# A change to a kernel

A Trainium2 kernel in raw Bass. Each change is traced through the code before it is run; then its result is given, and at the end why.

## The inputs

From the reference program:

~~~python
kernel_name = 'mk_prb_d2_jaxref_r8_79d5a0'
~~~

The reference program's inputs, by name, type and shape:

~~~text
L0_attn_hidden_states: float32 [1, 1024, 512]
L0_attn_Wq: float32 [512, 512]
L0_attn_Wkv: float32 [512, 32]
L0_attn_Wo: float32 [512, 512]
L0_ffn_qweight: int32 [8, 512, 16]
L0_ffn_lut4: float32 [512, 16]
L0_ffn_lut8: float32 [512, 256]
L0_ffn_bias: float32 [512]
L1_attn_wq: float32 [4096, 512]
L1_attn_wk: float32 [1024, 512]
L1_attn_wv: float32 [1024, 512]
L1_attn_wo: float32 [512, 4096]
L1_ffn_gate_w: float32 [1376, 512]
L1_ffn_up_w: float32 [1376, 512]
L1_ffn_down_w: float32 [512, 1376]
L1_ffn_gate_a: float32 [16, 512]
L1_ffn_gate_b: float32 [1376, 16]
L1_ffn_up_a: float32 [16, 512]
L1_ffn_up_b: float32 [1376, 16]
L1_ffn_down_a: float32 [16, 1376]
L1_ffn_down_b: float32 [512, 16]
~~~

## The kernel

This version passes the check below. Parts that the changes do not touch are left out, as marked.

~~~python
from contextlib import ExitStack
import concourse.bass as bass
from concourse import mybir
ALU = mybir.AluOpType
ACT = mybir.ActivationFunctionType
AX = mybir.AxisListType
F32 = mybir.dt.float32
F32R = mybir.dt.float32r
BF16 = mybir.dt.bfloat16
I32 = mybir.dt.int32
P = 128
S, D = 1024, 512
ST, DT, BLK = S // P, D // P, 512
NB = S // BLK
EARLY = 6
EPS = 1e-5
H0, HD0 = 32, 16
# ... lines 18 to 28 stand in the diff
FH, RANK = 1376, 16
FT = -(-FH // P)
FLAST = FH - (FT - 1) * P
RS, RROWS = 32, 96
BEGIN = 2 * P
class Count:
    def __init__(self, sem):
        self.sem, self.n = sem, 0
    def inc(self, ins, by=1):
        ins.then_inc(self.sem, by)
        self.n += by
        return self.n
def products(pe, out, left, right, first, last):
    (lh, ll), (rh, rl) = left, right
    pe.matmul(out, lh, rh, start=first, stop=False)
    pe.matmul(out, lh, rl, start=False, stop=False)
    return pe.matmul(out, ll, rh, start=False, stop=last)
def build(nc, a):
    ctx = ExitStack()
    with ctx:
        def sb(name, shape, dt):
            return ctx.enter_context(nc.sbuf_tensor(name, shape, dt))
        keep = {
            "resid": sb("resid", [P, ST, D], F32),
            "xth": sb("xth", [P, DT, S], F32R),
            "xtl": sb("xtl", [P, DT, S], F32R),
            "identf": sb("identf", [P, P], F32),
# ... lines 56 to 65 left out
class Norm:
    def __init__(self, nc, ctx, keep, name, xn, bank):
        def sb(n, shape, dt=F32):
            return ctx.enter_context(nc.sbuf_tensor(name + n, shape, dt))
        def sem(n):
            return ctx.enter_context(nc.semaphore(name + n))
        self.x, self.xn, self.bank = keep["resid"], xn, bank
        self.xth, self.xtl, self.identf = keep["xth"], keep["xtl"], keep["identf"]
# ... lines 74 to 76 left out
        self.step = sem("norm_step")
        self.veps_ready, self.sd_ready = sem("veps_ready"), sem("sd_ready")
        self.xn_ready, self.turned = sem("xn_ready"), sem("turned")
        self.high_ready, self.low_ready = sem("high_ready"), sem("low_ready")
    def vector(self, nc, dve, arrived, meanwhile=lambda: None):
        step = Count(self.step)
        for st in range(ST):
# ... lines 84 to 86 left out
        for st in range(ST):
# ... lines 88 to 109 left out
        for st in range(ST):
# ... lines 111 to 116 left out
    def tensor(self, nc, pe, tiles):
        for st in tiles:
            pe.wait_ge(self.xn_ready, st + 1)
            for c in range(DT):
                last = nc.tensor.transpose(self.bank(st)[:, c * P:(c + 1) * P], self.xn[:, st, c * P:(c + 1) * P], self.identf[:])
            last.then_inc(self.turned, 1)
# ... lines 123 to 126 left out
        for st in range(ST):
# ... lines 128 to 130 left out
def tri(t):
    return P * t * (t + 1) // 2
# ... lines 133 to 140 left out
def layer0(nc, a, keep):
    ctx = ExitStack()
    with ctx:
        def sb(name, shape, dt=F32):
            return ctx.enter_context(nc.sbuf_tensor(name, shape, dt))
        def sem(name):
            return ctx.enter_context(nc.semaphore(name))
        resid, xth, xtl = keep["resid"], keep["xth"], keep["xtl"]
        identf, identb, masku = keep["identf"], keep["identb"], keep["masku"]
        ps = ctx.enter_context(nc.psum_tensor("ps0", [P, 8, 512], F32))
        def bank(b):
            return ps[:, b % 8, :]
        xn = sb("xn0", [P, ST, D])
        bits = xn[:, 0:DT, :].rearrange("p c n -> p (c n)").bitcast(I32)
        woraw = xn[:, DT:2 * DT, :]
        norm = Norm(nc, ctx, keep, "l0_", xn, bank)
        esq, enorm, maskf, masks = sb("esq", [P, ST]), sb("enorm", [P, ST]), sb("maskf", [P, 1]), sb("masks", [P, ST], I32)
        flag = sb("flag", [1, 1], I32)
        credit = sb("credit", [1, 1])
        qstack = sb("qstack", [P, H0, S], BF16)
        kstack = sb("kstack", [P, tri(ST)], BF16)
        wqh, wql = sb("wqh", [P, DT, D], F32R), sb("wql", [P, DT, D], F32R)
        wlh, wll = wqh, wql
        wl = sb("wl", [P, DT, D])
        vaug = sb("vaug", [P, ST, 32])
        negm = sb("negm", [P, 2, H0])
        mrows = sb("mrows", [H0, 3, P], BF16)
        acc_sb, rden = sb("acc_sb", [P, P]), sb("rden", [P, 4])
        biasb = sb("biasb", [P, D])
        mrest = biasb[0:H0, 0:P]
# ... lines 171 to 178 stand in the diff
            wkv = sbe("wkv", [P, DT, 2 * HD0])
# ... lines 180 to 193 stand in the diff
            rbits = rare.enter_context(nc.sbuf_tensor("rbits", [P, DT * D], I32))
            rhot = rare.enter_context(nc.sbuf_tensor("rhot", [P, D], F32))
            rsum = rare.enter_context(nc.sbuf_tensor("rsum", [P, D], F32))
        x_in = [sem(f"x_in{i}") for i in range(4)]
        const_in, wkv_in, wq_in, wo_in = sem("const_in"), sem("wkv_in"), sem("wq_in"), sem("wo_in")
        aux_in, qw_in, lut_in, bias_in = sem("aux_in"), sem("qw_in"), sem("lut_in"), sem("bias_in")
        esq_ready, mask_ready = sem("esq_ready"), sem("mask_ready")
        wk_high, wk_low, wq_high, wq_low, wo_high, wo_low = (sem(n) for n in ("wk_high", "wk_low", "wq_high", "wq_low", "wo_high", "wo_low"))
        k_ps, v_ps, q_ps = sem("k_ps"), sem("v_ps"), sem("q_ps")
# ... lines 203 to 215 stand in the diff
        any_turned, any_step, flag_ready = sem("any_turned"), sem("any_step"), sem("flag_ready")
        rare_step, rare_w, rare_turned, rare_split, rare_y, rare_used = (
# ... lines 218 to 225 stand in the diff
        def m_bank(t, j):
# ... lines 227 to 244 stand in the diff
        def lead(t):
            return min(t + 1, 3 if t >= LATE else 2)
        def place(t, kt, odd):
            return kt % 4 if t >= LATE else (odd * (t + 1) + kt) % 2
        def distance(t, hg, kt):
            return 2 if t < LATE or (isinstance(hg, int) and hg == 0 and kt < 2) else 4
        def groups(eng, t, step):
            step(t, 0, 0, (t, 1, 1))
            with eng.Fori(0, 2) as pair:
                step(t, pair * 2 + 1, 1, (t, pair * 2 + 2, 0))
                step(t, pair * 2 + 2, 0, (t, pair * 2 + 3, 1))
            for hg in range(5, HG0 - 1):
                step(t, hg, hg % 2, (t, hg + 1, 1 - hg % 2))
            step(t, HG0 - 1, 1, (t + 1, 0, 0) if t + 1 < ST else None)
        MORE = 2
        def maxima_beside(t, hg):
            if isinstance(hg, int) and hg >= HG0 - MORE:
                return (t + 2, hg - (HG0 - MORE)) if t + 2 < ST else None
            return (t + 1, hg + MORE) if t + 1 < ST else None
        def turns_maxima(t, hg):
            return isinstance(hg, int) and hg == HG0 - MORE and t + 1 < ST
        @block.sync
        def _(sp):
            for i in range(4):
                sp.dma_start(resid[:, 2 * i:2 * i + 2, :], a["x"].rearrange("(t p) d -> p t d", p=P)[:, 2 * i:2 * i + 2, :]).then_inc(x_in[i], 16)
            sp.dma_start(identf[:], a["identf"]).then_inc(const_in, 16)
            sp.dma_start(identb[:], a["identb"]).then_inc(const_in, 16)
            sp.dma_start(masku[:], a["masku"]).then_inc(const_in, 16)
# ... lines 273 to 283 stand in the diff
            for t in range(ST):
                sp.wait_ge(m_split, 3 * t + 3)
                if t:
                    sp.wait_ge(m_rows, 48 * t)
                for i in range(3):
                    sp.dma_start(qstack[K_ROWS + i:K_ROWS + i + 1, :, t * P:(t + 1) * P], mrows[:, i, :]).then_inc(m_rows, 16)
            sp.wait_ge(head_done, HG0 * ST + 1)
            sp.dma_start(luth, a["lut8"].rearrange("(c p) k -> p c k", p=P)).then_inc(luth_in, 16)
            sp.wait_ge(luth_in, 16)
# ... lines 293 to 346 stand in the diff
                width = (t + 1) * P
                for c0 in range(0, width, 512):
                    w = min(512, width - c0)
                    diag = c0 + w == width
                    pe.matmul(ps[:, b0 + c0 // 512, 0:w], qstack[0:K_ROWS, h, t * P:(t + 1) * P],
                              kstack[0:K_ROWS, tri(t) + c0:tri(t) + c0 + w], start=True, stop=not diag)
# ... lines 353 to 355 left out
            def m_turn(t):
                pe.wait_ge(m_free, H0 * (t + 1) + MCREDIT)
                if t:
                    pe.wait_ge(m_split, 3 * t)
                    pe.wait_ge(head_done, HG0 * t - MORE)
# ... lines 361 to 414 left out
            def turn(t, hg):
                u = hg + (HG0 * t - 1)
                pe.wait_ge(acc_copied, u + 1)
                if not (isinstance(u, int) and u == 0):
                    pe.wait_ge(head_done, u + 1)
                pe.wait_ge(m_split, 3 * min(t + (2 if isinstance(hg, int) and hg >= HG0 - MORE else 1), ST))
# ... lines 421 to 441 stand in the diff
            last.then_inc(wl_turned, 1)
            def turn_att(t):
                pe.wait_ge(head_done, HG0 * ST + 1)
                if t >= 2:
                    pe.wait_ge(att_low, t - 1)
                for c in range(DT):
                    last = nc.tensor.transpose(ps[:, 6 + t % 2, c * P:(c + 1) * P], xn[:, t, c * P:(c + 1) * P], identf[:])
# ... lines 449 to 468 left out
            with pe.If(some > 0):
# ... lines 470 to 475 left out
                for t in range(ST):
                    if t >= 2:
                        pe.wait_ge(rare_used, 2 * t - 2)
                    for c in range(DT):
                        last = products(pe, ps[:, 6 + t % 2, :], (xth[:, c, t * P:(t + 1) * P], xtl[:, c, t * P:(t + 1) * P]),
# ... lines 481 to 483 left out
        def _(act):
            act.wait_ge(wkv_in, 16)
            nc.scalar.activation(wkh[:, :, 0:AUX].rearrange("p c (r d) -> p c r d", r=7),
                                 wkv[:, :, 0:HD0].unsqueeze(2).to_broadcast([P, DT, 7, HD0]), ACT.Copy).then_inc(wk_high, 1)
            nc.scalar.activation(wkh[:, :, AUX:P], wkv[:, :, HD0:2 * HD0], ACT.Copy).then_inc(wk_high, 1)
# ... lines 489 to 530 stand in the diff
                at = place(t, kt, odd)
                if not (isinstance(n, int) and n < 2):
                    act.wait_ge(av_done, n + 1 - distance(t, hg, kt))
                nc.scalar.activation(pt[:, at, :], ps[:, TB[at], :], ACT.Exp).then_inc(exp_done, 1)
            def unit_group(t, hg, odd, following):
# ... lines 536 to 541 left out
                        exponential(nt, nhg, k, nodd)
                act.wait_ge(av_done, unit(t, hg, t + 1))
                if not (t == 0 and isinstance(hg, int) and hg == 0):
                    act.wait_ge(acc_turned, hg + HG0 * t)
                nc.scalar.activation(acc_sb[:], ps[:, ACCB, 0:P], ACT.Copy).then_inc(acc_copied, 1)
# ... lines 547 to 553 stand in the diff
                if t == 1:
                    act.wait_ge(wo_in, 16)
                    for c in range(DT):
                        nc.scalar.activation(woh[:, c, :], woraw[:, c, :], ACT.Copy).then_inc(wo_high, 1)
            act.wait_ge(wl_turned, 1)
            for c in range(DT):
                nc.scalar.activation(wlh[:, c, :], bank(c), ACT.Copy).then_inc(wl_high, 1)
            for t in range(ST):
# ... lines 562 to 564 left out
                nc.scalar.activation(atth[:, t % 2, :, :], bank(6 + t % 2).rearrange("p (c s) -> p c s", c=DT), ACT.Copy).then_inc(att_high, 1)
        @block.vector
        def _(dve):
# ... lines 568 to 572 left out
            def split_wkv():
                dve.wait_ge(wk_high, 2)
                nc.vector.tensor_tensor(wkl[:, :, 0:AUX].rearrange("p c (r d) -> p c r d", r=7),
                                        wkv[:, :, 0:HD0].unsqueeze(2).to_broadcast([P, DT, 7, HD0]),
                                        wkh[:, :, 0:AUX].bitcast(F32).rearrange("p c (r d) -> p c r d", r=7), ALU.subtract).then_inc(wk_low, 1)
                nc.vector.tensor_tensor(wkl[:, :, AUX:P], wkv[:, :, HD0:2 * HD0], wkh[:, :, AUX:P].bitcast(F32), ALU.subtract).then_inc(wk_low, 1)
            norm.vector(nc, dve, lambda e, st: e.wait_ge(x_in[st // 2], 16), split_wkv)
            def parts(src, scale, n, part0, part1, part2):
                dve.wait_ge(kq_part[0], n + 1)
                if n >= 2:
                    dve.wait_ge(kq_part[2], n - 1)
                nc.vector.scalar_tensor_tensor(out=rest[:, n % 2, :], in0=src, scalar=scale, in1=part0,
                                               op0=ALU.mult, op1=ALU.subtract).then_inc(kq_rest, 1)
# ... lines 586 to 661 stand in the diff
                width = (t + 1) * P
                nc.vector.tensor_reduce(negm[:, t % 2, bass.ds(h, 1)], ps[:, m_bank(t, j):m_bank(t, j) + 4 // m_slots(t), :].rearrange("p b c -> p (b c)")[:, 0:width],
                                        AX.X, ALU.max, negate=True).then_inc(m_free, 1)
            def maxima(t, hg, js=range(4)):
                for j in js:
                    head_max(t, hg * 4 + j, j)
            def split_max(t):
# ... lines 669 to 671 left out
                src = ps[0:H0, TURNB, 0:P]
                nc.vector.tensor_copy(mrows[:, 0, :], src).then_inc(m_split, 1)
                dve.wait_ge(m_split, 3 * t + 1)
                nc.vector.tensor_tensor(mrest, src, mrows[:, 0, :], ALU.subtract).then_inc(any_step, 1)
# ... lines 676 to 679 left out
            def normalise(t, hg):
                u = hg + (HG0 * t - 1)
                dve.wait_ge(acc_turned, u + 1)
                src = ps[:, TURNB, 0:P].rearrange("p (h d) -> p h d", h=4)
                nc.vector.reciprocal(rden[:], src[:, :, HD0]).then_inc(norm_step, 1)
                dve.wait_ge(norm_step, u + 1)
                if isinstance(hg, int) and hg == 0:
                    dst = xn[:, t - 1, (H0 - 4) * HD0:H0 * HD0]
                else:
                    dst = xn[:, t, bass.ds(hg * 64 - 64, 64)]
                nc.vector.tensor_tensor(dst.rearrange("p (h d) -> p h d", h=4), src[:, :, 0:HD0],
                                        rden[:].unsqueeze(2).to_broadcast([P, 4, HD0]), ALU.mult).then_inc(head_done, 1)
            dve.wait_ge(xb_ready, ST)
            with dve.Fori(0, HG0) as hg:
                maxima(0, hg)
# ... lines 695 to 700 stand in the diff
                    maxima(*beside, (0,))
                if turns_maxima(t, hg):
                    split_max(t + 1)
                if beside:
# ... lines 705 to 712 stand in the diff
                with dve.Fori(1, 5) as hg:
                    group(t, hg)
                for hg in range(5, HG0):
                    group(t, hg)
            normalise(ST, 0)
            dve.wait_ge(wl_turned, 1)
            for c in range(DT):
                dve.wait_ge(wl_high, c + 1)
                nc.vector.tensor_tensor(wll[:, c, :], bank(c), wlh[:, c, :].bitcast(F32), ALU.subtract).then_inc(wl_low, 1)
# ... lines 722 to 740 left out
            with dve.If(some > 0):
# ... lines 742 to 769 left out
                for c in range(DT):
                    nc.vector.tensor_copy(wlh[:, c, :], bank(c)).then_inc(rare_split, 1)
                    dve.wait_ge(rare_split, 2 * c + 1)
                    nc.vector.tensor_tensor(wll[:, c, :], bank(c), wlh[:, c, :].bitcast(F32), ALU.subtract).then_inc(rare_split, 1)
                for t in range(ST):
# ... lines 775 to 777 left out
                    nc.vector.tensor_tensor(rsum[:], ps[:, 6 + t % 2, :], xn[:, t, :], ALU.add).then_inc(rare_used, 1)
                    dve.wait_ge(rare_used, 2 * t + 1)
                    dve.wait_ge(x1_ready, ST)
                    nc.vector.copy_predicated(resid[:, t, :], masks[:, t:t + 1].to_broadcast([P, D]), rsum[:]).then_inc(rare_used, 1)
                dve.wait_ge(rare_used, 2 * ST)
                for t in range(ST):
                    next_stats(t)
        @block.gpsimd
# ... lines 786 to 817 stand in the diff
PT_RING, W_RING, RAW_RING = 4, 3, 2
AHEAD = 3
NPAIR, NUNIT, NHEADS = len(PAIRS), len(UNITS), 2 * len(PAIRS)
NCHUNK, NFILL = 2 + G1, NB * (2 + G1)
ROT_STEPS = 4 + 9
NTOK = len(PAIRS) // 2
def group_steps(more):
    turns = [("turn", u) for u in range(NUNIT)]
    main = [[] for _ in PAIRS]
    for u, (j, k) in enumerate(UNITS):
# ... lines 828 to 831 left out
    for j in range(NPAIR):
# ... lines 833 to 841 left out
        if more and j >= NPAIR - 2:
            half = NFILL // 2
# ... lines 844 to 875 left out
def layer1(nc, a, keep):
    ctx = ExitStack()
    with ctx:
        def sb(name, shape, dt=F32):
            return ctx.enter_context(nc.sbuf_tensor(name, shape, dt))
        def sem(name):
            return ctx.enter_context(nc.semaphore(name))
        resid, xth, xtl = keep["resid"], keep["xth"], keep["xtl"]
        identf, identb, masku = keep["identf"], keep["identb"], keep["masku"]
        ps = ctx.enter_context(nc.psum_tensor("ps1", [P, 8, 512], F32))
        def bank(b):
            return ps[:, b % 8, :]
# ... lines 888 to 891 left out
        wh, wl = sb("wh", [P, W_RING, BLK], F32R), sb("wl1", [P, W_RING, BLK], F32R)
        woh, wol = sb("woh1", [P, G1, D], F32R), sb("wol1", [P, G1, D], F32R)
# ... lines 894 to 897 left out
        norm = Norm(nc, ctx, keep, "l1_", None, bank)
        with ExitStack() as early:
            norm.xn = early.enter_context(nc.sbuf_tensor("xn1", [P, ST, D], F32))
        with ExitStack() as late:
            def sbl(name, shape, dt=F32):
                return late.enter_context(nc.sbuf_tensor(name, shape, dt))
# ... lines 904 to 914 left out
        bank_filled, high_ready, low_ready, av_unit = sem("bank_filled"), sem("bk_high"), sem("bk_low"), sem("av_unit")
        o_high, o_low, y_added = sem("o_high"), sem("o_low"), sem("y_added")
        next_in = [sem(f"next_in{i}") for i in range(3)]
        k0_init, waited, low_rank_zero = sem("k0_init"), sem("waited"), sem("low_rank_zero")
# ... lines 919 to 937 left out
        def walk(eng, step, lag=0, late_step=None, before_last=lambda: None):
# ... lines 939 to 965 left out
        def _(sp):
            def load(c, g, k):
                r = k % RAW_RING
                src = a["w1"][g, c] if c < NCHUNK else a["wo1"][g, c - NCHUNK]
# ... lines 970 to 979 left out
            def group(g, chunks):
                for k in range(chunks):
                    sp.wait_ge(w_split, g * CHUNKS + (NCHUNK + k - RAW_RING + 1))
                    if k < G1:
                        load(NCHUNK + k, g, k)
                    else:
                        load(k - G1, g + 1, k)
# ... lines 987 to 1118 left out
        def _(act):
# ... lines 1120 to 1151 left out
            def late_step(s, g):
                kind, n = s
                if kind in ("qk", "qknext"):
# ... lines 1155 to 1158 left out
                    src = qk_banks(n)[:, 0:(t + 1) * P] if t else pbuf(n)
# ... lines 1160 to 1164 left out
        def _(dve):
# ... lines 1166 to 1173 left out
            def rope(f, g):
# ... lines 1175 to 1180 left out
                cols = slice(f % NB * BLK, (f % NB + 1) * BLK)
                src = bank(f % 4)
# ... lines 1183 to 1237 left out
        def _(pool):
# ... lines 1239 to 1243 left out
            def rotated(f, gg):
# ... lines 1245 to 1254 left out
                cols = slice(f % NB * BLK, (f % NB + 1) * BLK)
# ... lines 1256 to 1295 left out
def load_chunk(sp, a, raw, j, par, which, n, arrived):
    k = 3 * par + which
    if which < 2:
        name = "gate" if which == 0 else "up"
        src = a[name + "_last"] if n < P else a[name + "_main"][j]
        sp.dma_start(raw[:, k, 0:DT * n], src).then_inc(arrived, 16)
    else:
        src = a["down_main"][j] if n == P else a["down_last"]
        sp.dma_start(raw[0:n, k, :], src).then_inc(arrived, 16)
def gated(nc, a, keep):
    ctx = ExitStack()
    with ctx:
        def sb(name, shape, dt=F32):
            return ctx.enter_context(nc.sbuf_tensor(name, shape, dt))
        def sem(name):
            return ctx.enter_context(nc.semaphore(name))
        resid, xth, xtl = keep["resid"], keep["xth"], keep["xtl"]
        ps = ctx.enter_context(nc.psum_tensor("ps2", [P, 8, 512], F32))
        raw, low0 = keep["raw"], keep["rot"]
        wh, wl = sb("wh2", [P, 6, BLK], F32R), sb("wl2", [P, 6, BLK], F32R)
        sg, hid = sb("sg", [P, NB, BLK]), sb("hid", [P, NB, BLK])
        hidh, hidl = sb("hidh", [P, 2, S], F32R), sb("hidl", [P, 2, S], F32R)
        araw, identf = keep["araw"], keep["identf"]
# ... lines 1319 to 1325 left out
        waited = sem("waited2")
# ... lines 1327 to 1336 left out
        A_TILES = ((4, 0, 4), (5, 4, 8), (4, 8, 12), (5, 12, 16), (4, 16, 19))
# ... lines 1338 to 1368 left out
        def _(pe):
            pe.sem_inc(down_filled, 1)
            def turn_a(i):
                bank, c0, c1 = A_TILES[i]
# ... lines 1373 to 1451 left out
        def _(act):
            nc.scalar.activation(*spread(0, 2 * DT), ACT.Copy).then_inc(gu_spread, 1)
            def high_a(i):
                bank, c0, c1 = A_TILES[i]
# ... lines 1456 to 1500 left out
        def _(dve):
# ... lines 1502 to 1507 left out
            def split_a(i):
                bank, c0, c1 = A_TILES[i]
                dve.wait_ge(a_high, i + 1)
                part = sta[RS:2 * RS, c0 * P:c1 * P]
# ... lines 1512 to 1514 left out
            def add(j, which):
# ... lines 1516 to 1555 left out
        def _(pool):
# ... lines 1557 to 1566 left out
            def hidden(j):
                n, par = rows(j), j % 2
                for b in range(NB):
                    pool.wait_ge(hid_high, 2 * j + (b + 1))
                    cols = slice(b * BLK, (b + 1) * BLK)
# ... lines 1572 to 1582 left out
def _constants():
    import numpy as np
    bf = mybir.dt.np(BF16)
    def parts(v):
        v = np.asarray(v, np.float32)
        p0 = v.astype(bf)
        p1 = (v - p0.astype(np.float32)).astype(bf)
        return [p0, p1, (v - p0.astype(np.float32) - p1.astype(np.float32)).astype(bf)]
# ... lines 1591 to 1607 left out
    sel = np.zeros((P, 8, 3, AUX), bf)
# ... lines 1609 to 1655 left out
~~~

## The check

Each version is built for the chip and then run in the instruction-level simulator with its race detector on. The run must end, and the outputs must be finite and agree with the reference within bounds. A version can fail by a data race, a semaphore race, a deadlock, NaN or inf, wrong values, a read of memory that it has not written, or a refusal by the build. The simulator fills memory that was never written with NaN and refuses most reads of bytes that still belong to an earlier tile.

## Change 1, to the kernel above

~~~diff
--- before.py
+++ after.py
@@ -18,11 +18,13 @@
 HG0 = H0 // 4
 AUX, K_ROWS, T_ROWS = 112, 121, 124
 QPARTS = (0, 1, 0, 1, 0, 1, 2)
+QT = H0 * HD0 // P
+NQ = QT * NB
+QRING = 4
 KPARTS = (0, 0, 1, 1, 2, 2, 0)
 PT0 = 4
-CODES_AT = (1, 1, 2, 2, 2, 2, 1, 5)
 NPLANE, WORDS, CODES_L, CODES_H = 8, 16, 16, 256
-CUT = D * (D // P) // HG0
+NIBBLES = 8
 EST_T = 64.0
 H1, KV1, HD1 = 32, 8, 128
 G1 = H1 // KV1
@@ -171,8 +173,8 @@
         qw = sb("qw", [P, NPLANE, DT, WORDS], I32)
         lutl = sb("lutl", [P, DT, CODES_L])
         idx = sb("idx", [P, DT * D], BF16)
-        onehot = sb("onehot", [P, 2, CUT])
-        lut2 = sb("lut2", [P, CODES_L, HG0])
+        onehot = sb("onehot", [P, D])
+        nibble = sb("nibble", [P, 2], I32)
         with ExitStack() as early:
             def sbe(name, shape, dt=F32):
                 return early.enter_context(nc.sbuf_tensor(name, shape, dt))
@@ -180,14 +182,14 @@
             vrows = sbe("vrows", [P, S])
             wkh, wkl = sbe("wkh", [P, DT, P], F32R), sbe("wkl", [P, DT, P], F32R)
             rest = sbe("rest", [P, 2, BLK])
-            parts_sb = [sbe(f"part{i}", [P, 2, S], BF16) for i in range(3)]
-            sel = sbe("sel", [P, 8, 3, AUX], BF16)
+            kparts = [sbe(f"kpart{i}", [P, S], BF16) for i in range(3)]
+            qparts = [sbe(f"qpart{i}", [P, QRING, BLK], BF16) for i in range(3)]
         with ExitStack() as late:
             def sbl(name, shape, dt=F32):
                 return late.enter_context(nc.sbuf_tensor(name, shape, dt))
+            pt = sbl("pt0", [P, PT0, BLK])
             woh, wol = sbl("woh", [P, DT, D], F32R), sbl("wol", [P, DT, D], F32R)
             atth, attl = sbl("atth", [P, 2, DT, P], F32R), sbl("attl", [P, 2, DT, P], F32R)
-            pt = sbl("pt0", [P, PT0, BLK])
         luth = qstack[:, 0:2, :].rearrange("p h s -> p (h s)").bitcast(F32).rearrange("p (c k) -> p c k", c=DT)
         with ExitStack() as rare:
             ridx = rare.enter_context(nc.sbuf_tensor("ridx", [P, DT * D], F32))
@@ -203,13 +205,12 @@
         kq_part = [sem(f"kq_part{i}") for i in range(3)]
         kq_rest = sem("kq_rest")
         v_rows, v_ready, v_init = sem("v_rows"), sem("v_ready"), sem("v_init")
-        sel_in, lut2_made, k_placed = sem("sel_in"), sem("lut2_made"), sem("k_placed")
-        place_filled, placed = sem("place_filled"), [sem("placed_act"), sem("placed_dve")]
+        k_placed, q_placed = sem("k_placed"), [sem(f"q_placed{n}") for n in range(NQ)]
         m_filled, m_free = sem("m_filled"), sem("m_free")
         m_turned, m_split, m_rows = sem("m_turned"), sem("m_split"), sem("m_rows")
         t_filled, exp_done, av_done = sem("t_filled"), sem("exp_done"), sem("av_done")
         acc_copied, acc_turned, norm_step, head_done = (sem(n) for n in ("acc_copied", "acc_turned", "norm_step", "head_done"))
-        bit_step, idx_step, hot_made, wl_step, waited = (sem(n) for n in ("bit_step", "idx_step", "hot_made", "wl_step", "waited0"))
+        bit_step, idx_ready, hot_made, wl_step, waited = (sem(n) for n in ("bit_step", "idx_ready", "hot_made", "wl_step", "waited0"))
         wl_turned, wl_high, wl_low = sem("wl_turned"), sem("wl_high"), sem("wl_low")
         att_turned, att_high, att_low = sem("att_turned"), sem("att_high"), sem("att_low")
         o_ps, y_ps, xb_ready, t_ready, x1_ready = (sem(n) for n in ("o_ps", "y_ps", "xb_ready", "t_ready", "x1_ready"))
@@ -218,8 +219,8 @@
             sem(n) for n in ("rare_step", "rare_w", "rare_turned", "rare_split", "rare_y", "rare_used"))
         luth_in = sem("luth_in")
         block = ctx.enter_context(nc.Block())
-        K_PLACES = 4 + ST - 1
-        QT_PLACES = 8 * NB
+        K_PLACES = 4 * NB + ST - 1
+        Q_PLACED = 16 * len(QPARTS)
         MCREDIT = 4
         def m_slots(t):
             return 4 if (t + 1) * P <= BLK else 2
@@ -227,18 +228,17 @@
             return j % m_slots(t) * (4 // m_slots(t))
         TB = (4, 5, 0, 1)
         ACCB, TURNB = 6, 7
-        def parts_free(eng, n):
-            if n // NB == 1:
-                eng.wait_ge(k_placed, K_PLACES)
-            elif n // NB >= 2:
-                eng.wait_ge(place_filled, QT_PLACES * (n // NB - 1))
+        def k_index(b):
+            return b * (QT + 1)
+        def q_index(n):
+            return n + 1 + n // QT
         def q_bank(n):
             return ps[:, 3 + n % 4, :]
-        def place_bank(i):
-            return ps[0:AUX, (7, 0, 1, 2)[i % 4], :]
-        def all_placed(eng):
-            for sem_placed in placed:
-                eng.wait_ge(sem_placed, QT_PLACES * 4 // 2)
+        def q_slot(part, n):
+            return qparts[part][:, n % QRING, :]
+        def slot_free(eng, n):
+            if n >= QRING:
+                eng.wait_ge(q_placed[n - QRING], Q_PLACED)
         def unit(t, hg, kt):
             return hg * (t + 1) + (HG0 * t * (t + 1) // 2 + kt)
         LATE = ST - 1
@@ -273,11 +273,18 @@
             sp.dma_start(wkv[:], a["wkv0"].rearrange("(c p) n -> p c n", p=P)).then_inc(wkv_in, 16)
             sp.dma_start(wl[:], a["wq0"].rearrange("(c p) n -> p c n", p=P)).then_inc(wq_in, 16)
             sp.dma_start(qw[:], a["qw"].rearrange("l (c p) w -> p l c w", p=P)).then_inc(qw_in, 16)
-            sp.dma_start(lutl[:], a["lut4"].rearrange("(c p) k -> p c k", p=P)).then_inc(lut_in, 16)
-            sp.dma_start(sel[:], a["sel"]).then_inc(sel_in, 16)
+            sp.dma_start(biasb[:], a["bias"].partition_broadcast(P)).then_inc(bias_in, 16)
             sp.dma_start(qstack[AUX:K_ROWS, :, :], a["qaux"]).then_inc(aux_in, 16)
             sp.dma_start(kstack[AUX:T_ROWS, :], a["kaux"]).then_inc(aux_in, 16)
-            sp.dma_start(biasb[:], a["bias"].partition_broadcast(P)).then_inc(bias_in, 16)
+            sp.dma_start(lutl[:], a["lut4"].rearrange("(c p) k -> p c k", p=P)).then_inc(lut_in, 16)
+            for n in range(NQ):
+                qt, b = n % QT, n // QT
+                for part in range(3):
+                    sp.wait_ge(kq_part[part], q_index(n) + 1)
+                    for r, taken in enumerate(QPARTS):
+                        if taken == part:
+                            sp.dma_start(qstack[HD0 * r:HD0 * (r + 1), 8 * qt:8 * qt + 8, b * BLK:(b + 1) * BLK],
+                                         q_slot(part, n)).then_inc(q_placed[n], 16)
             sp.wait_ge(norm.turned, ST)
             sp.wait_ge(esq_ready, ST)
             sp.dma_start(woraw, a["wo0"].rearrange("(c p) n -> p c n", p=P)).then_inc(wo_in, 16)
@@ -293,54 +300,37 @@
         @block.tensor
         def _(pe):
             pe.wait_ge(const_in, 48)
-            norm.tensor(nc, pe, range(ST))
-            pe.wait_ge(wk_low, 2)
-            for b in range(NB):
+            norm.tensor(nc, pe, range(EARLY))
+            def project_k(b):
                 pe.wait_ge(norm.low_ready, ST // NB * (b + 1))
                 for c in range(DT):
                     last = products(pe, bank(b), (wkh[:, c, :], wkl[:, c, :]),
                                     (xth[:, c, b * BLK:(b + 1) * BLK], xtl[:, c, b * BLK:(b + 1) * BLK]), c == 0, c == DT - 1)
                 last.then_inc(k_ps, 1)
+            def project_q(n):
+                qt, b = n % QT, n // QT
+                if n < 4:
+                    pe.wait_ge(norm.low_ready, 4 + n)
+                else:
+                    pe.wait_ge(kq_rest, q_index(n - 4) + 1)
+                for c in range(DT):
+                    last = products(pe, q_bank(n), (wqh[:, c, qt * P:(qt + 1) * P], wql[:, c, qt * P:(qt + 1) * P]),
+                                    (xth[:, c, b * BLK:(b + 1) * BLK], xtl[:, c, b * BLK:(b + 1) * BLK]), c == 0, c == DT - 1)
+                last.then_inc(q_ps, 1)
+            pe.wait_ge(wk_low, 2)
+            project_k(0)
             pe.wait_ge(wq_low, DT)
-            def project_q(qt):
-                for n in (NB * qt, NB * qt + 1):
-                    b = n % NB
-                    if n >= 4:
-                        pe.wait_ge(kq_rest, NB + n - 3)
-                    for c in range(DT):
-                        last = products(pe, q_bank(n), (wqh[:, c, qt * P:(qt + 1) * P], wql[:, c, qt * P:(qt + 1) * P]),
-                                        (xth[:, c, b * BLK:(b + 1) * BLK], xtl[:, c, b * BLK:(b + 1) * BLK]), c == 0, c == DT - 1)
-                    last.then_inc(q_ps, 1)
-            def place_q(qt):
-                for i in range(3):
-                    pe.wait_ge(kq_part[i], NB + NB * (qt + 1))
-                for h in range(8):
-                    for b in range(NB):
-                        i = QT_PLACES * qt + NB * h + b
-                        if i == 1:
-                            pe.wait_ge(kq_rest, NB)
-                            pe.wait_ge(v_rows, NB)
-                        if i == 3:
-                            pe.wait_ge(v_ready, 1)
-                        if i >= 4:
-                            pe.wait_ge(placed[b], (i - 4) // NB + 1)
-                        for part in range(3):
-                            last = pe.matmul(place_bank(i), sel[:, h, part, :], parts_sb[part][:, (qt + 1) % 2, b * BLK:(b + 1) * BLK],
-                                             start=part == 0, stop=part == 2)
-                        last.then_inc(place_filled, 1)
             project_q(0)
+            norm.tensor(nc, pe, range(EARLY, ST))
+            for n in range(1, QT):
+                project_q(n)
+            project_k(1)
             for st in range(ST):
                 pe.wait_ge(v_rows, st // (ST // NB) + 1)
                 last = nc.tensor.transpose(ps[:, 2, st * 32:(st + 1) * 32], vrows[96:128, st * P:(st + 1) * P], identf[96:128, 96:128])
             last.then_inc(v_ps, 1)
-            pe.wait_ge(sel_in, 16)
-            for qt in range(4):
-                if qt < 3:
-                    project_q(qt + 1)
-                place_q(qt)
-            pe.wait_ge(mask_ready, 1)
-            pe.wait_ge(kq_rest, NB + 4 * NB)
-            nc.tensor.transpose(ps[0:1, 4, 0:P], maskf[:], identf[:]).then_inc(any_turned, 1)
+            for n in range(QT, NQ):
+                project_q(n)
             def m_scores(t, h, j):
                 pe.wait_ge(m_free, h + (t * H0 + MCREDIT + 1 - m_slots(t)))
                 b0 = m_bank(t, j)
@@ -421,21 +411,28 @@
                 nc.tensor.transpose(ps[:, TURNB, 0:P], acc_sb[:], identf[:]).then_inc(acc_turned, 1)
             pe.wait_ge(aux_in, 32)
             pe.wait_ge(k_placed, K_PLACES)
-            all_placed(pe)
-            with pe.Fori(0, HG0) as hg:
+            pe.wait_ge(kq_rest, NB + NQ)
+            pe.wait_ge(v_ready, 1)
+            for hg in range(HG0):
+                if hg % 2 == 0:
+                    pe.wait_ge(q_placed[hg // 2], Q_PLACED)
                 for j in range(4):
                     m_scores(0, hg * 4 + j, j)
             m_turn(0)
             for h in range(4 * MORE):
                 m_scores(1, h, h % 4)
-            pe.wait_ge(v_ready, 1)
+            pe.wait_ge(mask_ready, 1)
+            nc.tensor.transpose(ps[0:1, 4, 0:P], maskf[:], identf[:]).then_inc(any_turned, 1)
             pe.wait_ge(flag_ready, 1)
             pe.wait_ge(m_rows, 48)
             t_scores(0, 0, 0, 0)
             for t in range(ST):
+                if t == 1:
+                    for n in range(QT, NQ):
+                        pe.wait_ge(q_placed[n], Q_PLACED)
                 groups(pe, t, unit_group)
             turn(ST, 0)
-            pe.wait_ge(wl_step, 1 + CODES_L * HG0)
+            pe.wait_ge(wl_step, 1 + CODES_L * DT)
             for ot in range(DT):
                 for c in range(DT):
                     last = nc.tensor.transpose(ps[:, c, ot * P:(ot + 1) * P], wl[:, ot, c * P:(c + 1) * P], identf[:])
@@ -489,42 +486,39 @@
             norm.scalar_sqrt(nc, act)
             act.wait_ge(wq_in, 16)
             for c in range(DT):
-                nc.scalar.activation(wqh[:, c, :], wl[:, c, :], ACT.Copy).then_inc(wq_high, 1)
+                nc.scalar.activation(wqh[:, c, :].rearrange("p (q d h) -> p q d h", q=QT, d=HD0),
+                                     wl[:, c, :].rearrange("p (q h d) -> p q d h", q=QT, d=HD0), ACT.Copy).then_inc(wq_high, 1)
             norm.scalar_high(nc, act)
+            def two_parts(src, scale, n, out0, out1):
+                nc.scalar.activation(out0, src, ACT.Copy, scale=scale).then_inc(kq_part[0], 1)
+                act.wait_ge(kq_rest, n + 1)
+                nc.scalar.activation(out1, rest[:, n % 2, :], ACT.Copy).then_inc(kq_part[1], 1)
+            def k_parts(b):
+                act.wait_ge(k_ps, b + 1)
+                cols = slice(b * BLK, (b + 1) * BLK)
+                nc.scalar.activation(vrows[96:128, cols], ps[96:128, b, :], ACT.Copy).then_inc(v_rows, 1)
+                two_parts(bank(b), 1.0, k_index(b), kparts[0][:, cols], kparts[1][:, cols])
+            def q_two_parts(n):
+                act.wait_ge(q_ps, n + 1)
+                slot_free(act, n)
+                two_parts(q_bank(n), HD0 ** -0.5, q_index(n), q_slot(0, n), q_slot(1, n))
+            k_parts(0)
+            for n in range(QT):
+                q_two_parts(n)
+            k_parts(1)
             for st in range(ST):
                 act.wait_ge(norm.xn_ready, st + 1)
                 if st:
                     act.wait_ge(esq_ready, st)
-                nc.scalar.activation(rest[:, 0, :], xn[:, st, :], ACT.Square, accum_out=esq[:, st:st + 1]).then_inc(esq_ready, 1)
+                nc.scalar.activation(onehot[:], xn[:, st, :], ACT.Square, accum_out=esq[:, st:st + 1]).then_inc(esq_ready, 1)
             act.wait_ge(esq_ready, ST)
             nc.scalar.activation(enorm[:], esq[:], ACT.Sqrt).then_inc(esq_ready, 1)
-            def two_parts(src, scale, n, out0, out1):
-                nc.scalar.activation(out0, src, ACT.Copy, scale=scale).then_inc(kq_part[0], 1)
-                act.wait_ge(kq_rest, n + 1)
-                nc.scalar.activation(out1, rest[:, n % 2, :], ACT.Copy).then_inc(kq_part[1], 1)
-            for b in range(NB):
-                act.wait_ge(k_ps, b + 1)
-                cols = slice(b * BLK, (b + 1) * BLK)
-                nc.scalar.activation(vrows[96:128, cols], ps[96:128, b, :], ACT.Copy).then_inc(v_rows, 1)
-                two_parts(bank(b), 1.0, b, parts_sb[0][:, 0, cols], parts_sb[1][:, 0, cols])
-            def q_parts(qt):
-                for n in (NB * qt, NB * qt + 1):
-                    act.wait_ge(q_ps, n + 1)
-                    cols = slice(n % NB * BLK, (n % NB + 1) * BLK)
-                    parts_free(act, n)
-                    two_parts(q_bank(n), HD0 ** -0.5, NB + n, parts_sb[0][:, (qt + 1) % 2, cols], parts_sb[1][:, (qt + 1) % 2, cols])
-            q_parts(0)
             act.wait_ge(v_ps, 1)
             act.wait_ge(v_init, 2)
             nc.scalar.activation(vaug[:, :, 0:HD0], ps[:, 2, 0:ST * 32].rearrange("p (t d) -> p t d", t=ST)[:, :, HD0:32],
                                  ACT.Copy).then_inc(v_ready, 1)
-            for qt in range(4):
-                if qt < 3:
-                    q_parts(qt + 1)
-                for h in range(8):
-                    i = QT_PLACES * qt + NB * h
-                    act.wait_ge(place_filled, i + 1)
-                    nc.scalar.activation(qstack[0:AUX, 8 * qt + h, 0:BLK], place_bank(i), ACT.Copy).then_inc(placed[0], 1)
+            for n in range(QT, NQ):
+                q_two_parts(n)
             def exponential(t, hg, kt, odd):
                 n = unit(t, hg, kt)
                 act.wait_ge(t_filled, n + 1)
@@ -547,7 +541,6 @@
                 if following:
                     for k in range(before, lead(nt)):
                         exponential(nt, nhg, k, nodd)
-            all_placed(act)
             exponential(0, 0, 0, 0)
             for t in range(ST):
                 groups(act, t, unit_group)
@@ -586,76 +579,76 @@
                 dve.wait_ge(kq_rest, n + 1)
                 dve.wait_ge(kq_part[1], n + 1)
                 nc.vector.tensor_tensor(part2, rest[:, n % 2, :], part1, ALU.subtract).then_inc(kq_part[2], 1)
-            def take_bits(level, js):
-                for j in js:
-                    nc.vector.tensor_scalar(bits[:, j:DT * D:32], qw[:, level, :, :].rearrange("p c w -> p (c w)"),
-                                            j, 1, ALU.logical_shift_right, ALU.bitwise_and).then_inc(bit_step, 1)
-            def add_plane(level):
-                dve.wait_ge(bit_step, 32 * (level + 1))
-                if level == 0:
-                    nc.vector.tensor_copy(idx[:], bits).then_inc(idx_step, 1)
-                else:
-                    nc.vector.scalar_tensor_tensor(out=idx[:], in0=bits, scalar=float(1 << level),
-                                                   in1=idx[:], op0=ALU.mult, op1=ALU.add).then_inc(idx_step, 1)
-                dve.wait_ge(idx_step, level + 1)
-            dve.wait_ge(qw_in, 16)
-            dve.wait_ge(norm.turned, ST)
-            dve.wait_ge(esq_ready, ST)
-            take_bits(0, range(32))
-            add_plane(0)
-            for b in range(NB):
+            nc.vector.memset(nibble[:, 0:1], 0x1111).then_inc(bit_step, 1)
+            dve.wait_ge(bit_step, 1)
+            nc.vector.tensor_scalar(nibble[:, 1:2], nibble[:, 0:1], 16, None, ALU.logical_shift_left).then_inc(bit_step, 1)
+            dve.wait_ge(bit_step, 2)
+            nc.vector.tensor_tensor(nibble[:, 0:1], nibble[:, 0:1], nibble[:, 1:2], ALU.bitwise_or).then_inc(bit_step, 1)
+            def k_parts(b):
                 dve.wait_ge(k_ps, b + 1)
                 cols = slice(b * BLK, (b + 1) * BLK)
-                parts(bank(b), 1.0, b, *(part[:, 0, cols] for part in parts_sb))
-            for i in range(3):
-                dve.wait_ge(kq_part[i], NB)
-            whole = tri(ST - 1)
-            for lo, hi in ((0, 32), (32, 64), (64, 96), (96, AUX)):
-                part = KPARTS[lo // HD0]
-                nc.vector.tensor_copy(kstack[lo:hi, whole:whole + S], parts_sb[part][lo:hi, 0, :]).then_inc(k_placed, 1)
-            dve.wait_ge(k_placed, 4)
-            for t in range(ST - 1):
-                nc.vector.tensor_copy(kstack[0:AUX, tri(t):tri(t + 1)], kstack[0:AUX, whole:whole + (t + 1) * P]).then_inc(k_placed, 1)
-            def q_parts(qt):
-                for n in (NB * qt, NB * qt + 1):
-                    dve.wait_ge(q_ps, n + 1)
-                    cols = slice(n % NB * BLK, (n % NB + 1) * BLK)
-                    parts_free(dve, n)
-                    parts(q_bank(n), HD0 ** -0.5, NB + n, *(part[:, (qt + 1) % 2, cols] for part in parts_sb))
-            q_parts(0)
-            for qt in range(4):
-                if qt < 3:
-                    q_parts(qt + 1)
-                for h in range(8):
-                    i = QT_PLACES * qt + NB * h + 1
-                    dve.wait_ge(place_filled, i + 1)
-                    nc.vector.tensor_copy(qstack[0:AUX, 8 * qt + h, BLK:S], place_bank(i)).then_inc(placed[1], 1)
-                    if qt < 3:
-                        take_bits(qt + 1, range(4 * h, 4 * h + 4))
-                if qt < 3:
-                    add_plane(qt + 1)
-            dve.wait_ge(lut_in, 16)
-            for half in range(2):
-                nc.vector.tensor_copy(lut2[:].rearrange("p c (o i) -> p c o i", i=2)[:, :, :, half], lutl[:].rearrange("p o c -> p c o")).then_inc(lut2_made, 1)
-            dve.wait_ge(lut2_made, 2)
-            def codes(t, hg):
-                n = CODES_AT[t]
-                for i in range(n):
-                    k = hg * n + (HG0 * sum(CODES_AT[:t]) + i)
-                    if not (isinstance(k, int) and k == i):
-                        dve.wait_ge(wl_step, k + (1 if i == 0 else 0))
-                    c = sum(CODES_AT[:t]) + i
-                    part = slice(hg * CUT, (hg + 1) * CUT) if isinstance(hg, int) else bass.ds(hg * CUT, CUT)
-                    entry = slice(hg, hg + 1) if isinstance(hg, int) else bass.ds(hg, 1)
-                    nc.vector.tensor_scalar(onehot[:, i % 2, :], idx[:, part], float(c), lut2[:, c, entry],
-                                            ALU.is_equal, ALU.mult).then_inc(hot_made, 1)
+                n = k_index(b)
+                parts(bank(b), 1.0, n, *(part[:, cols] for part in kparts))
+                for i in range(3):
+                    dve.wait_ge(kq_part[i], n + 1)
+                whole = tri(ST - 1)
+                for lo, hi in ((0, 32), (32, 64), (64, 96), (96, AUX)):
+                    part = KPARTS[lo // HD0]
+                    nc.vector.tensor_copy(kstack[lo:hi, whole + b * BLK:whole + (b + 1) * BLK], kparts[part][lo:hi, cols]).then_inc(k_placed, 1)
+                dve.wait_ge(k_placed, 8 * b + 4)
+                for t in range(4 * b, min(4 * b + 4, ST - 1)):
+                    nc.vector.tensor_copy(kstack[0:AUX, tri(t):tri(t + 1)], kstack[0:AUX, whole:whole + (t + 1) * P]).then_inc(k_placed, 1)
+            def q_parts(n):
+                dve.wait_ge(q_ps, n + 1)
+                slot_free(dve, n)
+                parts(q_bank(n), HD0 ** -0.5, q_index(n), *(q_slot(part, n) for part in range(3)))
+            k_parts(0)
+            for n in range(QT):
+                q_parts(n)
+            k_parts(1)
+            for n in range(QT, NQ):
+                q_parts(n)
+            shifted = bits[:, 0:16 * DT * WORDS].rearrange("p (l k w) -> p l k w", l=4, k=4)
+            taken = bits[:, 16 * DT * WORDS:32 * DT * WORDS].rearrange("p (w j) -> p w j", j=16)
+            bit_count = Count(bit_step)
+            bit_count.n = 3
+            def bit_op(ins):
+                dve.wait_ge(bit_step, bit_count.inc(ins))
+            def shift_planes():
+                dve.wait_ge(qw_in, 16)
+                dve.wait_ge(norm.turned, ST)
+                planes = qw[:, 0:4, :, :].rearrange("p l c w -> p l (c w)")
+                for k in range(4):
+                    bit_op(nc.vector.tensor_scalar(shifted[:, :, k, :], planes, k, None, ALU.logical_shift_right))
+            def mask_planes():
+                flat = bits[:, 0:16 * DT * WORDS]
+                bit_op(nc.vector.tensor_tensor(flat, flat, nibble[:, 0:1].to_broadcast([P, 16 * DT * WORDS]), ALU.bitwise_and))
+            def join_planes():
+                for level in range(1, 4):
+                    bit_op(nc.vector.tensor_scalar(shifted[:, level, :, :], shifted[:, level, :, :], level, None, ALU.logical_shift_left))
+                bit_op(nc.vector.tensor_tensor(shifted[:, 0:2, :, :], shifted[:, 0:2, :, :], shifted[:, 2:4, :, :], ALU.bitwise_or))
+                bit_op(nc.vector.tensor_tensor(shifted[:, 0, :, :], shifted[:, 0, :, :], shifted[:, 1, :, :], ALU.bitwise_or))
+            def take_codes(half):
+                for i in range(4):
+                    bit_op(nc.vector.tensor_scalar(taken[:, :, 4 * i:4 * i + 4].rearrange("p w k -> p k w"), shifted[:, 0, :, :],
+                                                   4 * (4 * half + i), 15, ALU.logical_shift_right, ALU.bitwise_and))
+                bit_op(nc.vector.tensor_copy(idx[:].rearrange("p (w j) -> p w j", j=32)[:, :, 16 * half:16 * half + 16], taken))
+            def code_steps(hg):
+                if hg == 1:
+                    shift_planes()
+                elif hg == 2:
+                    mask_planes()
+                elif hg == 3:
+                    join_planes()
+                elif hg in (4, 5):
+                    take_codes(hg - 4)
+                    if hg == 5:
+                        dve.sem_inc(idx_ready, 1)
             dve.wait_ge(esq_ready, ST + 1)
             astep = Count(any_step)
             astep.inc(nc.vector.tensor_scalar(masks[:], enorm[:], EST_T, None, ALU.is_gt))
             dve.wait_ge(any_step, 1)
             nc.vector.tensor_reduce(maskf[:], masks[:], AX.X, ALU.max).then_inc(mask_ready, 1)
-            dve.wait_ge(any_turned, 1)
-            nc.vector.tensor_reduce(flag[:], ps[0:1, 4, 0:P], AX.X, ALU.max).then_inc(flag_ready, 1)
             def head_max(t, h, j):
                 n = h + t * H0
                 dve.wait_ge(m_filled, n + 1)
@@ -695,6 +688,8 @@
             split_max(0)
             for hg in range(MORE):
                 maxima(1, hg)
+            dve.wait_ge(any_turned, 1)
+            nc.vector.tensor_reduce(flag[:], ps[0:1, 4, 0:P], AX.X, ALU.max).then_inc(flag_ready, 1)
             def group(t, hg):
                 beside = maxima_beside(t, hg)
                 if beside:
@@ -705,8 +700,10 @@
                     maxima(*beside, (1, 2, 3))
                 if t or not (isinstance(hg, int) and hg == 0):
                     normalise(t, hg)
-                codes(t, hg)
-            for t in range(ST):
+            for hg in range(HG0):
+                group(0, hg)
+                code_steps(hg)
+            for t in range(1, ST):
                 if t == DT:
                     dve.wait_ge(wo_low, DT)
                 group(t, 0)
@@ -786,32 +783,32 @@
         def _(pool):
             for c in range(DT):
                 pool.wait_ge(wq_high, c + 1)
-                nc.gpsimd.tensor_tensor(wql[:, c, :], wl[:, c, :], wqh[:, c, :].bitcast(F32), ALU.subtract).then_inc(wq_low, 1)
+                nc.gpsimd.tensor_tensor(wql[:, c, :].rearrange("p (q d h) -> p q d h", q=QT, d=HD0),
+                                        wl[:, c, :].rearrange("p (q h d) -> p q d h", q=QT, d=HD0),
+                                        wqh[:, c, :].bitcast(F32).rearrange("p (q d h) -> p q d h", q=QT, d=HD0), ALU.subtract).then_inc(wq_low, 1)
             pool.wait_ge(wq_low, DT)
             nc.gpsimd.memset(wl[:], 0.0).then_inc(wl_step, 1)
             pool.wait_ge(bias_in, 16)
             for st in range(ST):
                 pool.wait_ge(norm.xn_ready, st + 1)
                 nc.gpsimd.tensor_tensor(resid[:, st, :], resid[:, st, :], biasb[:], ALU.add).then_inc(xb_ready, 1)
-            def codes(t, hg):
-                n = CODES_AT[t]
-                for i in range(n):
-                    k = hg * n + (HG0 * sum(CODES_AT[:t]) + i)
-                    pool.wait_ge(hot_made, k + 1)
-                    pool.wait_ge(wl_step, k + 1)
-                    pool.sem_inc(waited, 1)
-                    part = slice(hg * CUT, (hg + 1) * CUT) if isinstance(hg, int) else bass.ds(hg * CUT, CUT)
-                    flat = wl[:].rearrange("p c n -> p (c n)")
-                    nc.gpsimd.tensor_tensor(flat[:, part], flat[:, part], onehot[:, i % 2, :], ALU.add).then_inc(wl_step, 1)
-            for t in range(ST):
-                if CODES_AT[t]:
-                    codes(t, 0)
-                    with pool.Fori(1, HG0) as hg:
-                        codes(t, hg)
-                if t == 2:
-                    for c in range(DT):
-                        pool.wait_ge(wo_high, c + 1)
-                        nc.gpsimd.tensor_tensor(wol[:, c, :], woraw[:, c, :], woh[:, c, :].bitcast(F32), ALU.subtract).then_inc(wo_low, 1)
+            def codes(c0, c1):
+                for c in range(c0, c1):
+                    for ot in range(DT):
+                        k = DT * c + ot
+                        pool.wait_ge(wl_step, k + 1)
+                        nc.gpsimd.tensor_scalar(onehot[:], idx[:, ot * D:(ot + 1) * D], float(c), lutl[:, ot, c:c + 1],
+                                                ALU.is_equal, ALU.mult).then_inc(hot_made, 1)
+                        pool.wait_ge(hot_made, k + 1)
+                        nc.gpsimd.tensor_tensor(wl[:, ot, :], wl[:, ot, :], onehot[:], ALU.add).then_inc(wl_step, 1)
+            pool.wait_ge(lut_in, 16)
+            pool.wait_ge(esq_ready, ST)
+            pool.wait_ge(idx_ready, 1)
+            codes(0, CODES_L // 2)
+            for c in range(DT):
+                pool.wait_ge(wo_high, c + 1)
+                nc.gpsimd.tensor_tensor(wol[:, c, :], woraw[:, c, :], woh[:, c, :].bitcast(F32), ALU.subtract).then_inc(wo_low, 1)
+            codes(CODES_L // 2, CODES_L)
 QUADS = ((7, 0), (5, 2), (6, 1), (4, 3))
 PAIRS = [(t, p) for a, b in QUADS for t, p in ((a, 0), (b, 0), (a, 1), (b, 1))]
 UNITS = [(j, k) for j, (t, _) in enumerate(PAIRS) for k in range(0, t + 1, 2)]
~~~

### Trace

1. The hunks in order.
- Constants: `QT`=4, `NQ`=8, `QRING`=4 added; `CODES_AT` and `CUT` removed.
- SBUF: `onehot` becomes [P, D]; `nibble` replaces `lut2`; `kparts`/`qparts` replace `parts_sb`/`sel`; `pt` moves to the front of the late group.
- Semaphores: `q_placed[n]` replaces the placement semaphores, and `idx_ready` replaces `idx_step`. Index helpers change.
- SP: Q parts go by DMA into `qstack`, seven per n.
- PE: Q and K projection is reordered, the selection matmuls are gone, and the `any_turned` transpose moves later.
- ACT: Q weights are permuted to (q d h), the parts are reordered, and esq squares go into `onehot`.
- DVE: K placement is per block. The bit unpacking is rewritten and moved into the t=0 attention groups.
- Pool: the code loop is rewritten over 16 codes by 4 rows.

2. Space. `onehot` was 2·256·4=2048 B and is still 2048 B. `lut2` (512 B) goes and 8 B come. Early is now 512+4096+4096+4096+6144+12288=31232 B. Late is 8192+16384+8192=32768 B, as before, and it is the largest of the overlays. There is no growth at the maximum.

3. Overlay. Does `pt` slot 0 (bytes 0..2047) hit live early data? It lies over `wkv` and `vrows`. ACT has waited `v_ps`, which follows the transposes of `vrows`, and `k_ps`, which follows `wk_low`. `woh`/`wol` cover the end of `wkl`, `rest`, `kparts` and part of `qparts`. PE waits `q_placed[4..7]` at t=1, and ACT writes `woh` only from its t=1 block. Those orders hold, as far as the printed lines go.

4. Part numbering. `k_index(0)`=0, `q_index(0..3)`=1..4, `k_index(1)`=5, `q_index(4..7)`=6..9. ACT and DVE both run k0, q0–3, k1, q4–7, so `kq_part` and `kq_rest` match. `wait_ge(kq_rest, NB + NQ)` is 10, the full count.

5. PSUM before attention. `project_q(0)` writes bank 3 after `low_ready`≥4, so tile 3 is consumed. n=1,2,3 use banks 4,5,6 after ≥5,≥6,≥7. n=4 returns to bank 3 after `kq_rest`≥2, which is q0's rest. V uses bank 2 after project_k(1) waited for 8. `m_scores` on banks 0..3 come after `kq_rest`≥10 and `v_ready`. The mask transpose uses bank 4, and `flag_ready` is waited before `t_scores` writes bank 4. These close.

6. Does the split transpose pass deadlock? Tiles 6 and 7 come after `project_k(0)` and `project_q(0)`. Those need `low_ready`≥4, `wk_low` and `wq_low`, which come from tiles already turned and from the weight work. ACT converts Wq before `scalar_high`. Lines inside Norm are left out, but the printed counts show no cycle.

7. Q DMAs. Slot rows are (d h), 16·8=128, and the destination is [16, 8, 512], so elements and order agree. QPARTS has seven entries, so each `q_placed[n]` reaches 112=`Q_PLACED`, and only the total is waited. Slots are reused after `q_placed[n-4]`≥112. PE waits q_placed 0..3 at hg 0,2,4,6. Columns from 512 are first read for t=4 maxima, after the t=1 waits.

8. K placement: block 0 counts 4+4=8. Block 1 waits for 12, then adds 3, giving 15=`K_PLACES`. This agrees.

9. Pool: `wl_step` starts at 1 and k runs 0..63, so it ends at 65, which PE waits for. `onehot` is free of ACT after `esq_ready`≥8. `idx` is guarded by `idx_ready`, raised after the last `bit_op` wait. No fault is seen here.

10. The bit work. `bits = xn[:, 0:DT, :]...bitcast(I32)` is unchanged: words 0..2047 of `xn`, tiles 0..3. `shifted` is `bits[:, 0:16 * DT * WORDS]`, words 0..1023, so tiles 0 and 1. `taken` is words 1024..2047. Does anything else write those words while they are in use? The steps now run in `for hg in range(HG0): group(0, hg); code_steps(hg)`, and `group(0, hg)` ends with `normalise(0, hg)`. For t=0 and hg≥1 that writes `xn[:, t, bass.ds(hg * 64 - 64, 64)]`: words 0..63 at hg=1, 64..127 at hg=2, 128..191 at hg=3, 192..255 at hg=4. All of them lie inside `shifted`.

11. Run it by hand. At hg=1, normalise writes words 0..63 with `.then_inc(head_done, 1)`. `shift_planes` then waits only `qw_in` and `norm.turned`, both long met, and overwrites words 0..1023. At hg=2, normalise writes words 64..127, and the very next DVE instruction is `mask_planes`' tensor_tensor, which reads and writes words 0..1023. The last `bit_step` wait stood before that normalise, and nothing on DVE waits `head_done`. At hg=3, `join_planes` first touches levels 1..3 and later ORs level 0, words 0..255, including the newly written 128..191. The `bit_step` waits there cover the bit operations, not the head write.

12. Is this ordered by DVE's queue alone? The Trainium skill's VectorE page says the drain does not make a same-engine read-after-write safe. The kernel itself waits `norm_step` between `reciprocal` and its use on DVE. So at hg=2 the read of words 64..127 against the preceding write is unordered on every schedule, as is the write at hg=1 under `shift_planes`.

13. Were it ordered, the values would still be lost. Attention output words 0..63 of tile 0 become packed nibbles, and words 192..255 of the codes are float bits when `take_codes(0)` reads them. Packed nibbles taken as floats would include NaN patterns wherever bits 23..30 are all ones. `turn_att(0)` reads them much later.

14. Weighing. The riskiest change is the moved unpacking in a scratch area that the attention output already uses. The first thing met is the unsynchronised overlap on DVE at hg=1 and 2, certain on every schedule. NaN or wrong output from the same aliasing comes only later. The forecast is a data race report on `xn0`, with NaN or wrong values as the alternative if same-engine overlaps were let through.

Verdict before the run: it fails with a data race (chance of passing: 3 in 100).

### Result

The version failed with a data race.

~~~text
RaceCondition: Single-core race (core 0)
WRITE(xn0) without proper synchronization with prior op WRITE(xn0) which is DVE instruction #138, but this WRITE is only synchronized with DVE instructions through #137.
Prior Instruction I-6226 : DVE TensorTensor wait:S[norm_step]>=1 out=[dt.float32@xn0_set:[[4096, 128], [1, 64]]] in=[dt.float32@ps0_set+3584:[[4096, 128], [32, 4], [1, 16]], dt.float32@rden_set:[[4, 128], [1, 4], [0, 16]]] op=AluOpType.mult  update:S[head_done]++1
Current Instruction I-6229 : DVE TensorScalarPtr wait:S[l0_turned]>=8 out=[dt.int32@xn0_set:[[4096, 128], [256, 4], [1, 64]]] in=[dt.int32@qw_set:[[512, 128], [1, 256]], 0] op0=AluOpType.logical_shift_right reverse0=False op1=AluOpType.bypass reverse1=False apply_transpose=False is_tensor_scalar_addr=False is_scalar_tensor_tensor=False is_tensor_tensor_scan=False negate_second_output=False  update:S[bit_step]++1
~~~

## Trying a fix

Steps 10 to 12 found it: I-6226 is `normalise(0, 1)` writing `xn0` words 0..63, and I-6229 is the first shift of `shift_planes`, ordered only through #137. Another wait would leave step 13's lost values, so the scratch must leave tile 0, in `flat` too.

~~~diff
--- before.py
+++ after.py
@@ -609,5 +609,5 @@
             for n in range(QT, NQ):
                 q_parts(n)
-            shifted = bits[:, 0:16 * DT * WORDS].rearrange("p (l k w) -> p l k w", l=4, k=4)
+            shifted = bits[:, 8 * DT * WORDS:24 * DT * WORDS].rearrange("p (l k w) -> p l k w", l=4, k=4)
             taken = bits[:, 16 * DT * WORDS:32 * DT * WORDS].rearrange("p (w j) -> p w j", j=16)
             bit_count = Count(bit_step)
@@ -622,5 +622,5 @@
                     bit_op(nc.vector.tensor_scalar(shifted[:, :, k, :], planes, k, None, ALU.logical_shift_right))
             def mask_planes():
-                flat = bits[:, 0:16 * DT * WORDS]
+                flat = bits[:, 8 * DT * WORDS:24 * DT * WORDS]
                 bit_op(nc.vector.tensor_tensor(flat, flat, nibble[:, 0:1].to_broadcast([P, 16 * DT * WORDS]), ALU.bitwise_and))
             def join_planes():
~~~

`shifted` becomes words 512..1535, so the t=0 heads in tile 0 stay clear. `taken`, words 1024..2047, now overlaps levels 2 and 3, which are dead after `join_planes`; level 0 is words 512..767, and each bit operation is waited for. Tile 1 receives heads only at t=1, after the last code step. No space or count changes. The remaining risk is a hidden fault in the Pool code loop or the moved overlays, whose printed waits and counts agree. Chance of passing: 85 in 100.

The patched version passed the check.

The run confirms that the reported race is gone and that no other fault shows in the simulator; the patched version was not run on a chip. The patch cures the fault: scratch and t=0 heads no longer share words, no wait is added, and the change stays whole. The forecast's "Tile 1 receives heads only at t=1" is false: its last four come from `normalise(2, 0)`, still after the code steps.

## Why change 1 failed

The deciding rule, from the message, is that DVE program order alone does not order one write after another on the same words. Before change 1 all bit work ended before `maxima(0, hg)`, so tile 0 held no head output yet. A chip would be harmed even with perfect ordering: by the code, the shifts destroy head output that `turn_att(0)` reads (not run).

The trace in hindsight. Steps 10 and 11 decided it. One sentence of step 11 is false: at hg=3 the `bit_step` waits do cover the head write. The message counts synchronisation through an instruction number, and the first level shift of `join_planes` comes after that head write, so the wait on its `bit_step` covers the write before level 0 is touched.

Step 12 applies the page's read-after-write warning to the write at hg=1; for that pair the support is the message. Step 14 names hg=1 and 2 but misses hg=4, where the first instruction of `take_codes(0)` reads words 0..255 directly after the head write to 192..255.

Recounted and agreeing: 31232 and 32768 bytes, 10 parts, 112 per `q_placed`, 15 K placements, and a final `wl_step` of 65 (the memset and 64 code steps).

Steps 3 and 6 rest partly on left-out lines; the pass of the patched version supports their orders in the simulator only. Step 13's lost values were not run on their own, and the patched version does not have them, because its scratch area is apart from tile 0.

To carry over. When scratch work that borrows a buffer is moved later, into a loop that fills that buffer, compare the word ranges written on each trip. Where they meet, look for a wait that covers the earlier write, on that write or on a later compute instruction of the same VectorE queue, or for an explicit drain. Then ask whether the overwritten values are still read, because a wait does not keep them.
